# A change to a kernel

A Trainium2 kernel in raw Bass. Each change is traced through the code before it is run; then its result is given, and at the end why.

## The inputs

From the reference program:

~~~python
kernel_name = 'mk_cond_resid_d2_seqx_r2_c85c95'
~~~

The reference program's inputs, by name, type and shape:

~~~text
x: float32 [8, 512, 512]
cond_1024: float32 [8, 512]
L0_cond_base_layer: float32 [512, 512]
L0_cond_w1: float32 [512, 512]
L0_cond_b1: float32 [512]
L0_cond_w2: float32 [512, 8192]
L0_cond_b2: float32 [8192]
L0_cond_ln_g: float32 [512]
L0_cond_ln_b: float32 [512]
L1_cond_router_W: float32 [1024, 8]
L1_cond_router_bias: float32 [8]
L1_cond_w1: float32 [512, 1024]
L1_cond_w3: float32 [512, 1024]
L1_cond_w2: float32 [1024, 512]
L1_cond_W1e: float32 [8, 512, 512]
L1_cond_W2e: float32 [8, 512, 512]
~~~

## The kernel

This version passes the check below. Parts that the changes do not touch are left out, as marked.

~~~python
from contextlib import ExitStack
import concourse.bass as bass
from concourse import mybir
ALU = mybir.AluOpType
ACT = mybir.ActivationFunctionType
F32 = mybir.dt.float32
F32R = mybir.dt.float32r
I32 = mybir.dt.int32
U32 = mybir.dt.uint32
AX = mybir.AxisListType.X
ds = bass.ds
P = 128
TOPK = 2
LN_EPS = 1e-5
GATE_EPS = 1e-9
CH = 512
ROW, EROW, LAST = range(3)
COLS = 3
def build(nc, x, cond, base, cw1, cb1, cw2, cb2, ln_g, ln_b, rw, rb, w1, w3, w2, w1e, w2e, out):
    NB, T, D = x.shape
    KC = D // P
    TT = T // P
    HS = w1.shape[1]
    HC = HS // P
    E, _, HE = w1e.shape
    RK = cw2.shape[1] // (2 * D)
    N = NB * T
    NT = N // P
    GR = TT * P
    REGION = N + GR
    QC = 256
# ... lines 32 to 37 stand in the diff
    EARLY = 2
    CC = P * RK
    LOADS = cw2.shape[1] // CC
    RING = 3
    LOW, SCORES, STACK = 32, 64, 96
    KS = 72
    GB = 2
    GT = GB * TT
    NG = NB // GB
    NF = NB - 2
    HELD, KEPT = 0, 1
    F0 = 2
    xwh_d = nc.dram_tensor("xwh_d", (P, D), F32R, kind="Internal").ap()
    xwl_d = nc.dram_tensor("xwl_d", (P, D), F32R, kind="Internal").ap()
    x1_d = nc.dram_tensor("x1_d", (N, D), F32, kind="Internal").ap()
    xs_d = nc.dram_tensor("xs_d", (E * REGION, D), F32, kind="Internal").ap()
    tab_d = nc.dram_tensor("tab_d", (TAB, COLS), I32, kind="Internal").ap()
    ys_d = nc.dram_tensor("ys_d", (GROUPS_MAX * GR, D), F32, kind="Internal").ap()
    x_view = x.rearrange("b (t p) d -> p (b t) d", p=P)
    x1_view = x1_d.rearrange("(n p) d -> p n d", p=P)
    out_view = out.rearrange("b (t p) d -> p (b t) d", p=P)
    w1e_view = w1e.rearrange("e (k p) n -> p (e k) n", p=P)
    w2e_view = w2e.rearrange("e (k p) n -> p (e k) n", p=P)
    cw2_view = cw2.rearrange("(k p) n -> p k n", p=P)
    cb2_view = cb2.rearrange("(a k p r) -> p a k r", a=2, k=KC, p=P)
    xwh_rows = xwh_d.rearrange("(r a b) n -> a b r n", a=2, b=NB)
    xwl_rows = xwl_d.rearrange("(r a b) n -> a b r n", a=2, b=NB)
    def row_bc(v, parts):
        return v.rearrange("(a n) -> a n", a=1).broadcast_to([parts, v.shape[0]])
    with ExitStack() as ctx:
        def sb(name, shape, dt=F32, where=ctx):
            return where.enter_context(nc.sbuf_tensor(name, shape, dt))
        def sem(name):
            return ctx.enter_context(nc.semaphore(name))
        M = [ctx.enter_context(nc.psum_tensor(f"M{i}", [P, CH], F32)) for i in range(4)]
        K = [ctx.enter_context(nc.psum_tensor(f"K{i}", [P, CH], F32)) for i in range(2)]
        L = ctx.enter_context(nc.psum_tensor("L", [P, CH], F32))
        Rb = ctx.enter_context(nc.psum_tensor("Rb", [P, CH], F32))
        U = K
        V = [L, Rb]
        G = K + V
        def base_bank(b, t):
            n = b * TT + t
            return M[n % 2] if b == 1 else M[n % 4]
        CP = M[2:4]
        WP, TP, SP_, XWP = M[2], M[3], L, Rb
        with ExitStack() as st:
            w2c = sb("w2c", [P, RING, KC, CC], F32, st)
            with ExitStack() as z:
                w1c = sb("w1c", [P, KC, D], F32, z)
            baseT = sb("baseT", [P, KC, D], F32, st)
            hTz = sb("hTz", [P, KC, 4, 4 * RK], F32, st)
            actT = sb("actT", [P, 2, KC, 8], F32, st)
            b2v = sb("b2v", [P, 2, KC, RK], F32, st)
            b2rep = sb("b2rep", [P, KC, P], F32, st)
            bmask = sb("bmask", [P, NB], F32, st)
            Gm = sb("Gm", [P, NB, E], F32, st)
            XTB = sb("XTB", [P, KC, RK, 2, NB], F32, st)
        with ExitStack() as st:
            sb("up_hold", [P, 3, KC, HS], F32, st)
            x1tok3 = sb("x1tok3", [P, TT, D], F32, st)
            x1tok4 = sb("x1tok4", [P, TT, D], F32, st)
        xtok_b = w2c[:, 0, 2:4, :].rearrange("p k (u d) -> p (k u) d", u=2)
        w13h = sb("w13h", [P, 2, HS // QC, KC, QC], F32R)
        w13l = sb("w13l", [P, 2, HS // QC, KC, QC], F32R)
        with ExitStack() as st:
            bh = sb("bh", [P, KC, D], F32R, st)
            bl = sb("bl", [P, KC, D], F32R, st)
# ... lines 106 to 117 left out
        pos_all = sb("pos_all", [P, NT * TOPK])
        pos_int = sb("pos_int", [P, NT * TOPK], I32)
        ypos = sb("ypos", [P, NT * TOPK], I32)
        gate_all = sb("gate_all", [P, NT * TOPK])
        pos_fix = sb("pos_fix", [P, TT * TOPK], I32)
        gate_fix = sb("gate_fix", [P, TT * TOPK])
# ... lines 124 to 130 left out
        with ExitStack() as st:
# ... lines 132 to 137 left out
            msk = sb("msk", [P, GT, TOPK, E], F32, st)
            tk = sb("tk", [P, GT, TOPK, E], F32, st)
            sg = sb("sg", [P, GT * TOPK], F32, st)
# ... lines 141 to 146 left out
        step = sb("step", [P, NT * TOPK])
        slots = sb("slots", [P, NT * TOPK])
# ... lines 149 to 199 left out
        x1tok = [x1tok0, x1tok1, x1tok2, x1tok3, x1tok4, x1tok5, x1tok6, x1tok7]
# ... lines 201 to 211 left out
        with ExitStack() as st:
            xres = sb("xres", [P, TT, D], F32, st)
            total = sb("total", [P, TT, D], F32, st)
            x1raw = sb("x1raw", [P, KC, TT, P], F32, st)
            xq = sb("xq", [P, TT, 4, P], F32, st)
            sb("sum_hold", [P, 5, CH * 2], F32, st)
            yb = sb("yb", [P, TT * TOPK, D], F32, st)
        small_in = sem("small_in")
        net_in = sem("net_in")
        late_in = sem("late_in")
        w2c_in = [sem(f"w2c_in{i}") for i in range(RING)]
        wraw_in = [sem(f"wraw_in{i}") for i in range(2)]
        base_in = [sem(f"base_in{k}") for k in range(KC)]
        consts = sem("consts")
        waited = {e.engine: sem(f"waited_{n}") for n, e in
                  (("sp", nc.sync), ("pool", nc.gpsimd), ("dve", nc.vector), ("act", nc.scalar), ("pe", nc.tensor))}
        d0 = sem("d0")
        p0 = sem("p0")
        a0 = sem("a0")
        diag = sem("diag")
        base_hi = sem("base_hi")
        base_lo = sem("base_lo")
        b2_f = sem("b2_f")
        b2_ps = sem("b2_ps")
        bias_sb = sem("bias_sb")
        bt_ps = sem("bt_ps")
        bt_sb = sem("bt_sb")
        masked = sem("masked")
        cond_ps = sem("cond_ps")
        xw_f = sem("xw_f")
        xw_hi = sem("xw_hi")
        xw_lo = sem("xw_lo")
        xw_out = sem("xw_out")
        xwt_ps = sem("xwt_ps")
        xtb_sb = sem("xtb_sb")
        g_ps = sem("g_ps")
        g_sb = sem("g_sb")
        weff_ps = sem("weff_ps")
        sa_hi = sem("sa_hi")
        sa_lo = sem("sa_lo")
        sb_in = [sem(f"sb_in{i}") for i in range(2)]
        wsh = sem("wsh")
        wsl = sem("wsl")
        x_in = [sem(f"x_in{t}") for t in range(TT)]
        xb_in = [sem(f"xb_in{t}") for t in range(TT)]
        xt_ps = sem("xt_ps")
        xt_hi = sem("xt_hi")
        xt_lo = sem("xt_lo")
        main_ps = sem("main_ps")
        base_sb = sem("base_sb")
        s_ps = sem("s_ps")
        s_hi = sem("s_hi")
        s_lo = sem("s_lo")
        zt_sb = sem("zt_sb")
        corr_ps = sem("corr_ps")
        corr_f = sem("corr_f")
        held_in = sem("held_in")
        held_turned = sem("held_turned")
        tok_sb = sem("tok_sb")
        z_sb = sem("z_sb")
        ez = sem("ez")
        dr = sem("dr")
        masks = sem("masks")
        rank_ps = sem("rank_ps")
        ranks_rd = sem("ranks_rd")
        pos_rdy = sem("pos_rdy")
        x1_hi = sem("x1_hi")
        x1_lo = sem("x1_lo")
        held_hi = sem("held_hi")
        held_lo = sem("held_lo")
        held_sum = sem("held_sum")
        x1_out = [sem(f"x1_out{b}") for b in range(NB)]
        scat = [sem(f"scat{b}") for b in range(NB)]
        kept_in = sem("kept_in")
        kept_turned = sem("kept_turned")
        pads = sem("pads")
        pad_out = sem("pad_out")
        tabs = sem("tabs")
        dt_ = sem("dt")
        dy = sem("dy")
        ys_zero = sem("ys_zero")
        class Ffn:
            def __init__(self, tag):
                self.u_ps = sem(f"u_ps_{tag}")
                self.v_ps = sem(f"v_ps_{tag}")
                self.silu = sem(f"silu_{tag}")
                self.g_f = sem(f"g_f_{tag}")
                self.g_hi = sem(f"g_hi_{tag}")
                self.g_lo = sem(f"g_lo_{tag}")
                self.o_ps = sem(f"o_ps_{tag}")
                self.sum_ps = sem(f"sum_ps_{tag}")
        S, F = Ffn("s"), Ffn("f")
        gates = sem("gates")
        tab_out = sem("tab_out")
        tab_in = sem("tab_in")
        xr_in = sem("xr_in")
        xt_f = sem("xt_f")
        xg_hi = sem("xg_hi")
        xg_lo = sem("xg_lo")
        e1_in = sem("e1_in")
        e2_in = sem("e2_in")
        e1_hi = sem("e1_hi")
        e1_lo = sem("e1_lo")
        e2_hi = sem("e2_hi")
        e2_lo = sem("e2_lo")
        h_ps = sem("h_ps")
        h_g = sem("h_g")
        ht_hi = sem("ht_hi")
        ht_lo = sem("ht_lo")
        y_ps = sem("y_ps")
        y_sb = sem("y_sb")
        y_out = [sem(f"y_out{i}") for i in range(2)]
        xq_in = sem("xq_in")
        xq_turned = sem("xq_turned")
        xres_in = sem("xres_in")
        xf_hi = sem("xf_hi")
        xf_lo = sem("xf_lo")
        pos_f = sem("pos_f")
        y_in = sem("y_in")
        gate_f = sem("gate_f")
        acc = sem("acc")
        comb = sem("comb")
        out_st = sem("out_st")
        block = ctx.enter_context(nc.Block())
        D_VAR, D_AE, D_AET, D_HPRE, D_HT, D_TBS, D_TB = 3, 8, 9, 10, 14, 16, 17
        X_AFTER = {1: 0, 2: 1, 4: 2, 5: 3}
        X_LATE = {1: 0, 2: 1, 4: 2, 6: 3}
        LATE = range(EARLY + 1, NB - 1)
        def turned_at(b):
            return X_LATE if b in LATE else X_AFTER
        def closed_at(b):
            return {3: 0, 4: 1, 6: 2, 7: 3} if b in LATE else {2 * t + 1: t for t in range(TT)}
        def x_home(b):
            if b >= 3 and b % 2 == 1:
                return xtok_b, xb_in, (b - 3) // 2
            return xtok, x_in, b if b < 3 else b // 2 + 1
        K_USES = [("x", 0, 0), ("x", 0, 1), ("x", 0, 3)] + [("x", b, t) for b in range(1, NB) for t in range(TT)]
        K_AT = {u: n for n, u in enumerate(K_USES)}
        def k_bank(kind, b, t):
            if (kind, b, t) == ("x", 0, 2):
                return Rb
            return K[K_AT[kind, b, t] % 2]
        def k_free(eng, kind, b, t):
            n = K_AT[kind, b, t] - 2
            if n >= 0:
                was, wb, wt = K_USES[n]
                eng.wait_ge(xt_lo, wb * TT + wt + 1)
        def s_bank(b):
            return Rb if b == 1 else L
        def kept(eng, n):
            eng.wait_ge(*((base_sb, n + 1) if n < EARLY * TT else (tok_sb, n - EARLY * TT + 1)))
        def x1_ready(eng, b):
            eng.wait_ge(*((corr_f, b * TT + TT) if b < EARLY else (tok_sb, (b - EARLY) * TT + TT)))
        def corrected(eng, b):
            eng.wait_ge(corr_ps if b < EARLY else main_ps, b * TT + TT)
        def tok_left(eng, b):
            eng.wait_ge(scat[b], 16 * TT * TOPK)
            eng.wait_ge(x1_out[b], 16)
        def value(eng, col, at_, hi, lo=0):
            alone(eng)
            return eng.value_load(tab_i[0:1, ds(at_ * COLS + col, 1)], min_val=lo, max_val=hi)
        H_FREE, Y_FREE, YO_FREE = 2, KC, 16
        def groups(eng, body):
            last = value(eng, LAST, 0, GROUPS_MAX - 1, 1)
            with eng.Fori(0, last) as g:
                body(g, g + 1)
            body(last, None)
            return last
        def alone(eng):
            eng.sem_inc(waited[eng.engine], 1)
        def acc_before(m):
            return m * (2 * TT) if isinstance(m, int) and m <= 1 else m * (2 * TT) - TT
        def first(b):
            return isinstance(b, int) and b == 0
        def up_piece(i, quarter):
            return 3 * quarter + i
        def down_piece(quarter):
            return 3 * quarter + 2
        def piece_of(w13, w2x, n):
            if n % 3 < 2:
                return w13[:, n % 3, n // 3].rearrange("p k c -> p (k c)")
            return w2x[:, n // 3 * 2:n // 3 * 2 + 2].rearrange("p k n -> p (k n)")
        def before(eng, ffn, b, h, none):
            if h >= 2:
                eng.wait_ge(ffn.o_ps, b * (HC - 1) + (h - 1))
            elif not none:
                eng.wait_ge(*((ffn.o_ps, b * (HC - 1)) if h == 0 else (ffn.sum_ps, b * TT)))
        def ffn_act(act, ffn, b, none, after={}, amid={}):
            for h in range(HC):
                n = b * HC + h
                act.wait_ge(ffn.u_ps, n + 1)
                if h >= 2 or not none:
                    act.wait_ge(ffn.g_lo, n - 1)
                nc.scalar.activation(slf[:, h % 2], U[h % 2][:], ACT.Silu).then_inc(ffn.silu, 1)
                if h in amid:
                    amid[h]()
                act.wait_ge(ffn.g_f, n + 1)
                before(act, ffn, b, h, none)
                nc.scalar.copy(gTh[:, h % 2], slf[:, h % 2]).then_inc(ffn.g_hi, 1)
                if h in after:
                    after[h]()
        def ffn_dve(dve, ffn, b, after={}, amid={}):
            for h in range(HC):
                n = b * HC + h
                dve.wait_ge(ffn.silu, n + 1)
                dve.wait_ge(ffn.v_ps, n + 1)
                nc.vector.tensor_tensor(slf[:, h % 2], V[h % 2][:], slf[:, h % 2], ALU.mult).then_inc(ffn.g_f, 1)
                if h in amid:
                    amid[h]()
                dve.wait_ge(ffn.g_hi, n + 1)
                nc.vector.tensor_tensor(gTl[:, h % 2], slf[:, h % 2], gTh[:, h % 2].bitcast(F32),
                                        ALU.subtract).then_inc(ffn.g_lo, 1)
                if h in after:
                    after[h]()
        def load_piece(sp, n):
            if n > 1:
                sp.wait_ge(wsh, n - 1)
                sp.wait_ge(wsl, n - 1)
            if n % 3 < 2:
                src = (w1, w3)[n % 3].rearrange("(k p) c -> p k c", p=P)[:, :, n // 3 * QC:(n // 3 + 1) * QC]
                dst = wraw[n % 2][:].rearrange("p (k c) -> p k c", k=KC)
            else:
                src = w2.rearrange("(k p) n -> p k n", p=P)[:, n // 3 * 2:n // 3 * 2 + 2, :]
                dst = wraw[n % 2][:].rearrange("p (k c) -> p k c", k=2)
            sp.dma_start(dst, src).then_inc(wraw_in[n % 2], 16)
        def ranks(g):
            if g == NG - 1:
                return M[TT - 1][:, 0:(GT + 1) * E]
# ... lines 440 to 445 left out
        def _(sp):
# ... lines 447 to 463 left out
                else:
                    sp.wait_ge(xt_ps, (b - (1 if b < 3 else 2)) * TT + t + 1)
                sp.dma_start(home[:, t], x_view[:, b * TT + t, :]).then_inc(landed[t], 16)
            def store_tok(b):
                x1_ready(sp, b)
                sp.dma_start(x1_view[:, b * TT:(b + 1) * TT, :], x1tok[b][:]).then_inc(x1_out[b], 16)
            def store_held():
                sp.dma_start(x1_view[:, HELD * TT:(HELD + 1) * TT, :], x1tok[HELD][:]).then_inc(x1_out[HELD], 16)
            def quarters(b):
                return x1_d[ds(b * T, T), :].rearrange("(n t) (j f) -> j t n f", t=32, j=4)
            load_net(0)
            for t in range(TT):
                load_x(1, t)
            load_net(1)
            for dst, src in ((b2v[:, 0], cb2_view[:, 0]),
                             (b2v[:, 1], cb2_view[:, 1]),
                             (rbias[:], row_bc(rb, P))):
                sp.dma_start(dst, src).then_inc(late_in, 16)
            for n in range(2, 6):
                load_net(n)
            for t in range(TT):
                load_x(2, t)
            for n in range(6, LOADS):
                load_net(n)
            for b in (3, 4):
                for t in range(TT):
                    load_x(b, t)
            store_tok(0)
            store_tok(1)
            for b in range(EARLY, NB):
                if b > EARLY:
                    store_tok(b - 1)
                if b == 5:
                    tok_left(sp, HELD)
                    tok_left(sp, KEPT)
                    for j in range(4):
                        sp.dma_start(heldq[32 * j:32 * j + 32].rearrange("p t i f -> p (t i) f"), quarters(HELD)[j]
                                     ).then_inc(held_in, 16)
                if b == 4:
                    load_piece(sp, 0)
                if b == 6:
                    sp.wait_ge(main_ps, b * TT)
                    load_piece(sp, 1)
                for t in range(TT):
                    if b + 3 < NB:
                        load_x(b + 3, t)
            load_piece(sp, 2)
            load_piece(sp, 3)
            store_tok(NB - 1)
            load_piece(sp, 4)
            sp.wait_ge(main_ps, NB * TT)
            for j in range(4):
                sp.dma_start(keptq[32 * j:32 * j + 32].rearrange("p t i f -> p (t i) f"), quarters(KEPT)[j]
                             ).then_inc(kept_in, 16)
            for n in range(5, PIECES):
                load_piece(sp, n)
            pad_src = zeros[:].unsqueeze(1).broadcast_to([P, GR * D // (P * P), P])
            def fill_pads(e):
                alone(sp)
                row = sp.value_load(padi[0:1, ds(e, 1)], min_val=0, max_val=E * REGION - GR)
                sp.dma_start(xs_d[ds(row, GR), :].rearrange("(p r) (k c) -> p (r k) c", p=P, c=P), pad_src).then_inc(pad_out, 16)
            sp.wait_ge(pads, 1)
            with sp.Fori(0, E) as e:
                fill_pads(e)
            sp.wait_ge(tabs, 1)
            sp.dma_start(tab_d, tabi[0:TAB]).then_inc(tab_out, 16)
            sp.wait_ge(tab_out, 16)
            sp.dma_start(tab_i[:], tab_d.rearrange("(a p) c -> a (p c)", a=1)).then_inc(tab_in, 16)
            sp.wait_ge(tab_in, 16)
            for b in range(NB):
                if b != HELD:
                    tok_left(sp, b)
            sp.wait_ge(scat[HELD], 16 * TT * TOPK)
            sp.wait_ge(wsl, PIECES)
            sp.wait_ge(held_lo, TT)
            sp.wait_ge(x1_lo, KC)
            sp.wait_ge(S.v_ps, HC)
            sp.sem_inc(y_out[0], YO_FREE)
            sp.sem_inc(y_out[1], YO_FREE)
            def load_e1(g):
                row = value(sp, EROW, g, (E - 1) * KC)
                sp.dma_start(e1raw[:], w1e_view[:, ds(row, KC), :]).then_inc(e1_in, 16)
            def load_e2(g):
                row = value(sp, EROW, g, (E - 1) * KC)
                sp.dma_start(e2raw[:], w2e_view[:, ds(row, KC), :]).then_inc(e2_in, 16)
            def load_rows(g):
                row = value(sp, ROW, g, E * REGION - GR)
                rows = xs_d[ds(row, GR), :].rearrange("(n t) (j f) -> j t n f", t=32, j=4)
                for j in range(4):
                    sp.dma_start(xr[32 * j:32 * j + 32].rearrange("p t i f -> p (t i) f"), rows[j]).then_inc(xr_in, 16)
            def store_y(g, s):
                sp.wait_ge(y_sb, g * TT + (2 * s + 2 + Y_FREE))
                alone(sp)
                sp.dma_start(ys_d[ds(g * GR + s * (GR // 2), GR // 2), :].rearrange("(t p) d -> p t d", p=P),
                             yo[:, 2 * s:2 * s + 2]).then_inc(y_out[s], 16)
            load_e1(0)
            load_e2(0)
            sp.wait_ge(pad_out, 16 * E)
            load_rows(0)
            sp.wait_ge(held_sum, TT)
            store_held()
            sp.wait_ge(xt_f, TT)
            load_rows(1)
            sp.wait_ge(e1_lo, KC)
            load_e1(1)
            def load_group(g):
                sp.wait_ge(e2_lo, g * KC + KC)
                load_e2(g + 1)
                sp.wait_ge(xt_f, g * TT + 2 * TT)
                load_rows(g + 2)
                sp.wait_ge(e1_lo, g * KC + 2 * KC)
                load_e1(g + 2)
                store_y(g, 0)
                store_y(g, 1)
            last = value(sp, LAST, 0, GROUPS_MAX - 1, SURE - 1)
            with sp.Fori(0, GROUPS_MAX - SURE) as g:
                load_group(g)
                alone(sp)
                sp.dma_start(ys_d[ds(g * GR + SURE * GR, GR), :].rearrange("(p r) (k c) -> p (r k) c", p=P, c=P), pad_src
                             ).then_inc(ys_zero, 16)
            sp.wait_ge(ys_zero, 16 * (GROUPS_MAX - SURE))
            with sp.Fori(GROUPS_MAX - SURE, last - 1) as g:
                load_group(g)
            sp.wait_ge(e2_lo, last * KC)
            load_e2(last)
            store_y(last - 1, 0)
            store_y(last - 1, 1)
            sp.wait_ge(xt_f, last * TT + TT)
            alone(sp)
            sp.dma_start(xres[:], x1_view[:, KEPT * TT:(KEPT + 1) * TT, :]).then_inc(xres_in, 16)
            sp.wait_ge(h_ps, last * KC + KC)
            sp.wait_ge(xg_lo, last * TT + TT)
            def load_quarters(b):
                alone(sp)
                rows = quarters(b + F0)
                for j in range(4):
                    sp.dma_start(xq[32 * j:32 * j + 32].rearrange("p t i f -> p (t i) f"), rows[j]).then_inc(xq_in, 16)
            load_quarters(0)
            store_y(last, 0)
            store_y(last, 1)
            sp.wait_ge(acc, TT)
            sp.wait_ge(x1_out[HELD], 32)
            sp.dma_start(xres[:], x1_view[:, HELD * TT:(HELD + 1) * TT, :]).then_inc(xres_in, 16)
            sp.wait_ge(xq_turned, TT)
            load_quarters(1)
# ... lines 609 to 613 left out
            sp.dma_start(out_view[:, HELD * TT:(HELD + 1) * TT, :], total[:]).then_inc(out_st, 16)
            def fblock(b, ends):
                sp.wait_ge(acc, acc_before(b + 1) + TT)
                alone(sp)
                sp.dma_start(xres[:], x1_view[:, ds(b * TT + F0 * TT, TT), :]).then_inc(xres_in, 16)
                if not ends:
                    sp.wait_ge(xq_turned, b * TT + TT)
                    load_quarters(b + 1)
                sp.wait_ge(comb, (b + 2) * TT)
                alone(sp)
                sp.dma_start(out_view[:, ds(b * TT + (F0 - 1) * TT, TT), :], total[:]).then_inc(out_st, 16)
                for t in range(TT if ends else 0):
                    sp.wait_ge(comb, (b + 2) * TT + t + 1)
                    sp.dma_start(out_view[:, (b + F0) * TT + t:(b + F0) * TT + t + 1, :], total[:, t:t + 1]).then_inc(out_st, 16)
            with sp.Fori(1, NF - 1) as b:
                fblock(b, False)
            fblock(NF - 1, True)
            sp.wait_ge(out_st, 16 * (NB - 1 + TT))
        @block.gpsimd
        def _(pool):
            nc.gpsimd.memset(ident[:], 0.0).then_inc(consts, 1)
            nc.gpsimd.memset(ones[:], 1.0).then_inc(consts, 1)
            pool.wait_ge(consts, 2)
            nc.gpsimd.affine_select(out=ident[:], in_=ident[:], compare_op=ALU.not_equal, fill=1.0, base=0,
                                    pattern=[[-1, P]], channel_multiplier=1).then_inc(consts, 1)
            pool.wait_ge(base_lo, KC)
            nc.gpsimd.affine_select(out=upper[:], in_=ones[:], compare_op=ALU.is_gt, fill=0.0, base=0,
                                    pattern=[[1, P]], channel_multiplier=-1).then_inc(consts, 1)
            nc.gpsimd.iota(iota8[:], pattern=[[1, E]], base=0, channel_multiplier=0,
                           allow_small_or_imprecise_dtypes=True).then_inc(consts, 1)
            nc.gpsimd.iota(iotap[:], pattern=[[1, 1]], base=0, channel_multiplier=1,
                           allow_small_or_imprecise_dtypes=True).then_inc(consts, 1)
            nc.gpsimd.memset(zeros[:], 0.0).then_inc(consts, 1)
            nc.gpsimd.memset(hTz[:], 0.0).then_inc(consts, 1)
            nc.gpsimd.memset(SA[:].bitcast(F32), 0.0).then_inc(consts, 1)
            nc.gpsimd.memset(SB[:].bitcast(F32), 0.0).then_inc(consts, 1)
            nc.gpsimd.memset(XTB[:], 0.0).then_inc(consts, 1)
            nc.gpsimd.memset(stk[:].bitcast(F32), 0.0).then_inc(consts, 1)
            nc.gpsimd.memset(mkE[:], 0.0).then_inc(consts, 1)
            nc.gpsimd.memset(keep[:], 1.0).then_inc(consts, 1)
            pool.wait_ge(consts, 14)
            nc.gpsimd.memset(keep[:, :, 0:1], 0.0).then_inc(consts, 1)
            pool.wait_ge(late_in, 16 * 3)
            for k in range(KC):
                nc.gpsimd.tensor_copy(
                    b2rep[:, k].rearrange("p (r a b) -> p r a b", r=RK, a=2),
                    b2v[:, :, k].rearrange("p a r -> p r a").unsqueeze(3).broadcast_to([P, RK, 2, NB])).then_inc(b2_f, 1)
            def load_factors(b):
                i = b % 2
                if b >= 2:
                    corrected(pool, b - 2)
                alone(pool)
                for rows, src in (((0, RK), xwh_rows), ((RK, 2 * RK), xwh_rows), ((2 * RK, 3 * RK), xwl_rows),
                                  ((LOW, LOW + RK), xwh_rows)):
                    pool.dma_start(SB[rows[0]:rows[1], i], src[1, b]).then_inc(sb_in[i], 16)
            pool.wait_ge(xw_hi, 1)
            alone(pool)
            pool.dma_start(xwh_d, XWh[:]).then_inc(xw_out, 16)
            pool.wait_ge(xw_lo, 1)
            alone(pool)
            pool.dma_start(xwl_d, XWl[:]).then_inc(xw_out, 16)
            pool.wait_ge(consts, 15)
            pool.wait_ge(xw_out, 32)
            for b in range(5):
                load_factors(b)
            for b in range(NB):
                if b in (2, 3, 4):
                    load_factors(b + 3)
                pool.wait_ge(pos_rdy, b // GB + 1)
                x1_ready(pool, b)
                alone(pool)
# ... lines 685 to 690 stand in the diff
            pool.wait_ge(tab_in, 16)
            last = value(pool, LAST, 0, GROUPS_MAX - 1, 1)
            pool.wait_ge(tabs, 3)
            pool.wait_ge(ys_zero, 16 * (GROUPS_MAX - SURE))
            for s in range(2):
                pool.wait_ge(y_out[s], last * 16 + (16 + YO_FREE))
            pool.wait_ge(y_ps, last * TT + (TT + Y_FREE))
            alone(pool)
            def gather(b, m):
                nc.gpsimd.tensor_copy(pos_fix[:], ypos[:, ds(b * (TT * TOPK), TT * TOPK)]).then_inc(pos_f, 1)
                pool.wait_ge(pos_f, m + 1)
                if not (isinstance(m, int) and m == 0):
                    pool.wait_ge(comb, m * TT)
                alone(pool)
                for c in range(TT * TOPK):
                    pool.indirect_dma_start(
                        out=yb[:, c, :], out_offset=None, in_=ys_d,
                        in_offset=bass.IndirectOffsetOnAxis(ap=pos_fix[:, c:c + 1].bitcast(U32), axis=0)
                    ).then_inc(y_in, 16)
                pool.wait_ge(y_in, (m + 1) * (16 * TT * TOPK))
            gather(KEPT, 0)
            gather(HELD, 1)
            with pool.Fori(0, NF) as b:
                gather(b + F0, b + 2)
        @block.scalar
        def _(act):
            def cut_piece(i):
                act.wait_ge(wraw_in[i % 2], 16 * (i // 2 + 1))
                nc.scalar.copy(piece_of(w13h, w2h, i), wraw[i % 2][:]).then_inc(wsh, 1)
            def xt_hi_(b, t):
                act.wait_ge(xt_ps, b * TT + t + 1)
                if b >= 3 and t == 0:
                    act.wait_ge(s_ps, b - 2)
                    act.wait_ge(main_ps, (b - 3) * TT + TT)
                nc.scalar.copy(xT[b % 3][0][:, :, t * P:(t + 1) * P],
                               k_bank("x", b, t)[:].rearrange("p (c n) -> p c n", c=KC)).then_inc(xt_hi, 1)
            def held_hi_(t):
                act.wait_ge(held_turned, t + 1)
                if t == 0:
                    act.wait_ge(main_ps, (NB - 1) * TT)
                nc.scalar.copy(heldh[:, :, t * P:(t + 1) * P], heldT[:, :, t]).then_inc(held_hi, 1)
            def keep_tok(b, t):
                act.wait_ge(main_ps, b * TT + t + 1)
                if b == 2:
                    act.wait_ge(xw_out, 32)
                nc.scalar.copy(x1tok[b][:, t], base_bank(b, t)[:]).then_inc(base_sb if b < EARLY else tok_sb, 1)
            def st_hi(b):
                act.wait_ge(s_ps, b + 1)
                if b > 0:
                    corrected(act, b - 1)
                nc.scalar.copy(stk[0:LOW + RK], s_bank(b)[0:LOW + RK, :]).then_inc(s_hi, 1)
            def exp_scores(g):
                act.wait_ge(z_sb, g + 1)
                nc.scalar.activation(ex[:], zx[:], ACT.Exp, scale=-1.0).then_inc(ez, 1)
            act.wait_ge(d0, D_VAR)
            nc.scalar.activation(stats[:, 9:10], stats[:, 8:9], ACT.Sqrt).then_inc(a0, 1)
            for k in range(KC):
                xt_hi_(0, k)
                act.wait_ge(diag, k + 1)
                nc.scalar.copy(bh[:, k].rearrange("p (j c f) -> p c j f", j=4, c=KC),
                               basep[:, k].rearrange("p (c j f) -> p c j f", j=4, c=KC)).then_inc(base_hi, 1)
            act.wait_ge(d0, D_HPRE)
            nc.scalar.activation(hpT[:], hpT[:], ACT.Gelu).then_inc(a0, 1)
            for t in range(TT):
                keep_tok(0, t)
            for t in range(TT):
                xt_hi_(1, t)
            act.wait_ge(b2_ps, 1)
            nc.scalar.copy(biasXW[:], TP[:]).then_inc(bias_sb, 1)
            def keep_turned(o):
                act.wait_ge(bt_ps, o + 1)
# ... lines 762 to 933 left out
        def gate_weights(dve):
# ... lines 935 to 940 left out
            gall = gate_all[:].rearrange("p (t k) -> p t k", k=TOPK)
# ... lines 942 to 950 left out
            link(tt(gall, gall, r.unsqueeze(2).broadcast_to([P, NT, TOPK]), ALU.mult))
            link(tt(gall, gall, h.unsqueeze(2).broadcast_to([P, NT, TOPK]), ALU.add))
        @block.vector
        def _(dve):
# ... lines 955 to 989 left out
            def add_low(b, t):
                dve.wait_ge(corr_ps, b * TT + t + 1)
                dve.wait_ge(base_sb, b * TT + t + 1)
                tt(x1tok[b][:, t], CP[(b * TT + t) % 2][:], x1tok[b][:, t], ALU.add).then_inc(corr_f, 1)
# ... lines 994 to 1099 left out
            def mark(g):
                link_r(nc.vector.tensor_copy(mx[:], mi[:]))
                link_r(tt(msk[:], iota8[:].unsqueeze(1).unsqueeze(1).broadcast_to([P, GT, TOPK, E]),
                          mx[:, :, 0:TOPK].unsqueeze(3).broadcast_to([P, GT, TOPK, E]), ALU.is_equal))
# ... lines 1104 to 1107 left out
            def weigh(g):
                link_r(tt(tk[:], msk[:], sx[:].unsqueeze(2).broadcast_to([P, GT, TOPK, E]), ALU.mult))
                link_r(nc.vector.tensor_reduce(
                    gate_all[:, g * GT * TOPK:(g + 1) * GT * TOPK].rearrange("p (t k) -> p t k", k=TOPK),
                    tk[:], AX, ALU.add))
            def places(g):
# ... lines 1114 to 1118 left out
                link_r(tt(tk[:], msk[:], at[:, :, 0:GT].rearrange("p e t -> p t e").unsqueeze(2)
                          .broadcast_to([P, GT, TOPK, E]), ALU.mult))
                link_r(nc.vector.tensor_reduce(sg[:].rearrange("p (t k) -> p t k", k=TOPK), tk[:], AX, ALU.add))
                cols = slice(g * GT * TOPK, (g + 1) * GT * TOPK)
# ... lines 1123 to 1138 left out
            add_low(1, 2)
            add_low(1, 3)
            add_condition(0)
            for b in range(EARLY, NB):
                if b not in LATE:
                    st_lo(b)
                    turn(b)
                for h in range(2 * TT):
                    if h in turned_at(b):
                        if b + 1 < NB:
                            xt_lo_(b + 1, turned_at(b)[h])
                        else:
                            held_lo_(X_AFTER[h])
                    if b in LATE and h == 1:
                        st_lo(b)
                        turn(b)
                    if b == 6 and h in X_AFTER:
                        turn_held(X_AFTER[h])
                    if b % 2 == 1 and h == (3 if b in LATE else 2):
                        add_condition(b // 2)
                    if h == (6 if b in LATE else 5) and (b == EARLY or b % 2 == 1):
                        choose(b // 2 if b > EARLY else 0)
                        mark(b // 2 if b > EARLY else 0)
                        weigh(b // 2 if b > EARLY else 0)
                    if (b, h) in PIECE_AT:
                        cut_piece(PIECE_AT[b, h])
                    if h == 4 and b in RANK_IN:
                        places(RANK_IN.index(b))
            cut_piece(2)
            def last_places():
                places(NG - 1)
                nc.vector.tensor_copy(padi[:], taken[:]).then_inc(pads, 1)
            def turn_kept():
                dve.wait_ge(kept_in, 64)
                for t in range(TT):
                    nc.vector.transpose(keptT[:, :, t].rearrange("p c (i n) -> p i c n", i=4),
                                        keptq[:, t].rearrange("p i (c f) -> p i c f", c=KC)).then_inc(kept_turned, 1)
            def cut_kept():
                for c in range(KC):
                    dve.wait_ge(x1_hi, c + 1)
                    tt(x1l[:, c], keptT[:, c].rearrange("p t n -> p (t n)"), x1h[:, c].bitcast(F32),
                       ALU.subtract).then_inc(x1_lo, 1)
            def turn_rows(g, t):
                dve.wait_ge(xr_in, g * 64 + 64)
                if not (first(g) and t < 2):
                    dve.wait_ge(xg_lo, g * TT + (t - 1))
                nc.vector.transpose(xt[:, t % 2].rearrange("p c (i n) -> p i c n", i=4),
                                    xr[:, t].rearrange("p i (c f) -> p i c f", c=KC)).then_inc(xt_f, 1)
            def cut_x(g, t):
                dve.wait_ge(xg_hi, g * TT + t + 1)
                cols = slice(t * P, (t + 1) * P)
                tt(x1l[:, :, cols], xt[:, t % 2], x1h[:, :, cols].bitcast(F32), ALU.subtract).then_inc(xg_lo, 1)
            def cut_e1(g, m):
                dve.wait_ge(e1_hi, g * KC + m + 1)
                cols = slice(m * P, (m + 1) * P)
                tt(e1l[:, :, cols], e1raw[:, :, cols], e1h[:, :, cols].bitcast(F32),
                   ALU.subtract).then_inc(e1_lo, 1)
            def cut_e2(g, m):
                dve.wait_ge(e2_hi, g * KC + m + 1)
                tt(e2l[:, m], e2raw[:, m], e2h[:, m].bitcast(F32), ALU.subtract).then_inc(e2_lo, 1)
            def cut_h(g, m):
                dve.wait_ge(ht_hi, g * KC + m + 1)
                tt(hTl[:, m], hg[:, m % 2], hTh[:, m].bitcast(F32), ALU.subtract).then_inc(ht_lo, 1)
            after = {h: lambda h=h: [cut_piece(n) for n in PIECE_AFTER[h]] for h in PIECE_AFTER}
            between = {5: turn_kept, 6: cut_kept}
            for h in between:
                after[h] = lambda h=h, was=after.get(h, lambda: None): (was(), between[h]())
            after[0] = lambda was=after[0]: (last_places(), was())
            after[7] = lambda: (tables(dve), rows_in_ys(dve), gate_weights(dve))
            ffn_dve(dve, S, 0, after)
            i = HELD
            dve.wait_ge(scat[i], 16 * TT * TOPK)
            dve.wait_ge(x1_out[i], 16)
            for t in range(TT):
                dve.wait_ge(S.sum_ps, t + 1)
                for j in range(4):
                    own = x1tok[i][:, t].rearrange("p (j c f) -> p j c f", j=4, c=KC)[:, j]
                    ins = nc.vector.scalar_tensor_tensor(
                        out=own, in0=M[t][:].rearrange("p (c j f) -> p j c f", j=4, c=KC)[:, j], scalar=1.0 / 3,
                        in1=own, op0=ALU.mult, op1=ALU.add)
                ins.then_inc(held_sum, 1)
            first_rows = {HC - 1: lambda: (cut_x(0, 0), turn_rows(0, 2), cut_x(0, 1), turn_rows(0, 3))}
            first_e1 = {2: lambda: (cut_e1(0, 0), cut_e1(0, 1)), 3: lambda: (cut_e1(0, 2), cut_e1(0, 3)),
                        5: lambda: (turn_rows(0, 0), turn_rows(0, 1))}
            ffn_dve(dve, S, 1, first_e1, first_rows)
            dve.wait_ge(tab_in, 16)
            cut_x(0, 2)
            cut_x(0, 3)
            dve.wait_ge(x1_out[HELD], 32)
            dve.sem_inc(ht_lo, H_FREE)
            def pass_group(g, n):
                cut_e2(g, 0)
                cut_e2(g, 1)
                cut_h(g, 0)
                cut_e2(g, 2)
                cut_e2(g, 3)
                cut_h(g, 1)
                if n is not None:
                    turn_rows(n, 0)
                    cut_e1(n, 0)
                    turn_rows(n, 1)
                    cut_e1(n, 1)
                cut_h(g, 2)
                if n is not None:
                    cut_e1(n, 2)
                cut_h(g, 3)
                if n is not None:
                    cut_e1(n, 3)
                    cut_x(n, 0)
                    turn_rows(n, 2)
                    cut_x(n, 1)
                    turn_rows(n, 3)
                    cut_x(n, 2)
                    cut_x(n, 3)
            last = groups(dve, pass_group)
            def prepare(b, m):
                nc.vector.tensor_copy(gate_fix[:], gate_all[:, ds(b * (TT * TOPK), TT * TOPK)]).then_inc(gate_f, 1)
                dve.wait_ge(gate_f, m + 1)
                dve.wait_ge(xres_in, m * 16 + 16)
                if not first(m):
                    dve.wait_ge(out_st, m * 16)
            def fused(t, part, scale, n, done_):
                if n is not None:
                    dve.wait_ge(acc, n)
                    ins = nc.vector.scalar_tensor_tensor(out=total[:, t], in0=part, scalar=scale, in1=total[:, t],
                                                         op0=ALU.mult, op1=ALU.add)
                else:
                    for j in range(4):
                        ins = nc.vector.scalar_tensor_tensor(
                            out=total[:, t].rearrange("p (c j f) -> p j c f", j=4, c=KC)[:, j],
                            in0=part.rearrange("p (c j f) -> p j c f", j=4, c=KC)[:, j], scalar=scale,
                            in1=xres[:, t].rearrange("p (j c f) -> p j c f", j=4, c=KC)[:, j],
                            op0=ALU.mult, op1=ALU.add)
                ins.then_inc(done_, 1)
            def add_shared(t, of, n, done_):
                if isinstance(of, int) and of == 0:
                    dve.wait_ge(S.sum_ps, TT + t + 1)
                else:
                    dve.wait_ge(F.sum_ps, of * TT - 2 * TT + (t + 1))
                fused(t, M[t][:], 1.0 / 3, n, done_)
            def add_expert(t, k, n, done_):
                c = t * TOPK + k
                fused(t, yb[:, c], gate_fix[:, c:c + 1], n, done_)
# ... lines 1282 to 1285 left out
            def end_sum(m):
                dve.wait_ge(y_in, m * (16 * TT * TOPK) + 16 * TT * TOPK)
                for k in range(TOPK):
                    for t in range(TT):
                        add_expert(t, k, acc_before(m) + (k * TT + t + 1), acc if k == 0 else comb)
            def whole_sum(b, m, ends):
                prepare(b, m)
                dve.wait_ge(y_in, (m + 1) * (16 * TT * TOPK))
                for k in range(TOPK):
# ... lines 1295 to 1311 left out
            ffn_dve(dve, F, 0, {2: lambda: end_sum(0), 3: lambda: turn_block(1), 5: lambda: whole_sum(HELD, 1, comb)})
# ... lines 1313 to 1322 left out
        def _(pe):
# ... lines 1324 to 1339 left out
            def base_half(b, t, half):
                n = b * TT + t
                bank, (xh, xl) = base_bank(b, t), xT[b % 3]
                if half == 0:
# ... lines 1344 to 1346 left out
                    elif b == 2:
# ... lines 1348 to 1660 left out
~~~

## The check

Each version is built for the chip and then run in the instruction-level simulator with its race detector on. The run must end, and the outputs must be finite and agree with the reference within bounds. A version can fail by a data race, a semaphore race, a deadlock, NaN or inf, wrong values, a read of memory that it has not written, or a refusal by the build. The simulator fills memory that was never written with NaN and refuses most reads of bytes that still belong to an earlier tile. The race detector takes semaphore waits and drains, with what follows from them, as order. Queue order serves between TensorE's matmuls and transposes, except in the row-tile case below; on another engine it does not order a compute instruction's write after an earlier compute instruction's read, whatever the distance. It also counts as data races, when nothing orders them, two engines on one PSUM bank and 32-partition quadrant, reads included; two matmuls from different row tiles of one tiling mode into one bank and quadrant; and two Pool instructions in which different Q7 cores both read or both write the same 16 partitions, the cores being counted from each operand's start partition. A wait on an engine's compute instruction covers its earlier compute instructions. Most reads of SBUF or PSUM bytes last written under another tensor's name are refused, padding included.

## Change 1, to the kernel above

~~~diff
--- before.py
+++ after.py
@@ -32,6 +32,7 @@
     PIECE = KC * QC
     PIECES = (2 * KC * HS + HC * D) // PIECE
     GROUPS_MAX = (N * TOPK + E * (GR - 1)) // GR
+    FLYING = 2
     SURE = N * TOPK // GR
     TAB = -(-(GROUPS_MAX + 1) // 8) * 8
     assert NB == 8 and T == D == HE == CH and TT == KC == 4 and E == 8 and HS == 1024 and RK == 8
@@ -685,6 +686,10 @@
                 for t in range(TT):
                     for k in range(TOPK):
                         c = (b * TT + t) * TOPK + k
+                        if t * TOPK + k >= FLYING:
+                            pool.wait_ge(scat[b], 16 * (t * TOPK + k - FLYING + 1))
+                        elif b > 0:
+                            pool.wait_ge(scat[b - 1], 16 * (TT * TOPK + t * TOPK + k - FLYING + 1))
                         pool.indirect_dma_start(
                             out=xs_d, out_offset=bass.IndirectOffsetOnAxis(ap=pos_int[:, c:c + 1].bitcast(U32), axis=0),
                             in_=x1tok[b][:, t, :], in_offset=None).then_inc(scat[b], 16)
~~~

### Trace

1. The diff, hunk by hunk.
 - Hunk 1 adds the Python constant `FLYING = 2` in `build`. It touches no memory, and no printed line uses the name for anything else.
 - Hunk 2, in the Pool scatter loop, adds `pool.wait_ge` on `scat[b]`, or on `scat[b - 1]` when b > 0, before each indirect DMA. Operands, offsets and increments of the DMA are unchanged.

2. The loop by hand. With TT = 4 and TOPK = 2, let i = t*TOPK + k run 0..7. Each DMA adds 16 to `scat[b]`, which ends at 128.
 - b = 0: i = 0 and 1 have no wait. i = 2 waits `scat[0]` >= 16, i = 3 waits 32, and i = 7 waits 96.
 - b = 3: i = 0 waits `scat[2]` >= 16*(8+0-2+1) = 112, i = 1 waits `scat[2]` >= 128, and i = 2 waits `scat[3]` >= 16.
 - b = 7: i = 0 waits `scat[6]` >= 112, and i = 7 waits `scat[7]` >= 96.

3. Can a wait never be met? At i = 2, DMAs 0 and 1 are already issued and bring 32 in all, against 16 asked. At i = 7, seven DMAs are issued (112) against 96. At the head of batch b, all eight of b-1 are issued (128) against 112 or 128. Each wait asks only for DMAs issued earlier on this queue. Those DMAs read `x1tok[b]` and `pos_int`, made ready before the loop by `pool.wait_ge(pos_rdy, b // GB + 1)` and `x1_ready(pool, b)`, and they need nothing later from Pool. The delayed `load_factors(b + 3)` follows only finite transfers. No deadlock comes from the new lines.

4. Indices: `scat[b - 1]` is reached only under `elif b > 0`, so there is no wrap to `scat[-1]`. `scat` has NB = 8 members, and the build has nothing new to refuse: a semaphore wait on Pool is already used throughout.

5. Which increments can meet each wait? Before b = 0, i = 2, the queue holds DMA 0 and DMA 1, both with `.then_inc(scat[b], 16)`, and nothing stands between their issues. The wait is `scat[0]` >= 16. Does it mean that DMA 0 landed? The Trainium skill, in the page on DMA bandwidth and descriptors, states that the 16 SDMA engines finish independently, each posting +1. With two DMAs in flight on one semaphore, early increments of the later fill the count of the earlier. So 9 from DMA 0 and 7 from DMA 1 meet 16 with neither complete. One queue does not cure this: the same page says that nothing orders DMAs across the engines.

6. Does an earlier wait narrow it? At i = 3 the wait is 32. DMAs 0, 1 and 2 are issued, 48 in all, so 32 can come from any mixture of three, because the wait at 16 proved no particular DMA complete. At b = 1, i = 0, the wait is 112 out of a possible 128, again short of all issued. Only the wait for 128 (b > 0, i = 1) covers every increment of its semaphore. The suspicion stands: seven waits across each later batch boundary and body, six in batch 0, are of this kind.

7. Does the older code wait on such partial counts anywhere printed? `tok_left` waits 16*TT*TOPK = 128, everything on `scat[b]`. `gather` waits `y_in` at (m+1)*128 before the next batch of gathers is issued. `xr_in` is asked at g*64+64, and `load_rows(1)` is issued only after `sp.wait_ge(xt_f, TT)`, itself behind the first 64. `wraw_in`, `x_in`, `y_out` and `sb_in` are split by slot. Each printed wait takes all increments issued up to an ordered point; the new ones depart from that.

8. Does the weak wait also expose data? The source `x1tok[b]` is released only through full counts, among them `tok_left` on SP and the `scat[i]` wait on Vector. The destination rows of `xs_d` are read after `tok_left(sp, b)` for every b except HELD, whose full `scat[HELD]` wait follows. The new waits guard no buffer and remove no order, so no new data race or wrong value follows. Later full waits at 128 remain sound. The lines computing `pos_int` are left out, but the change does not alter them.

9. Weighing: no hang, no operand fault and no data change is found. The one fault is certain on every schedule as a property of the program: the first bad wait is b = 0, i = 2, `scat[0]` >= 16 with DMAs 0 and 1 both outstanding on that semaphore. The forecast is that the race detector reports a semaphore race there, although the numbers themselves would be right.

Verdict before the run: it fails with a semaphore race (chance of passing: 5 in 100).

### Result

The version failed with a semaphore race.

~~~text
SemaphoreRace: Pool (I-875) waits for semaphore $188 scat0 >= 16, which can be met by Pool (I-869) (incremented it to 16) and also by Pool (I-872) (incremented it to 32): on hardware the wait may pass after either.
~~~

## Trying a fix

Step 5 found it: I-869 and I-872 are DMAs 0 and 1 of batch 0, and I-875 is the wait for `scat0` >= 16. Each wait must count every increment already issued, so DMAs go in pairs; the `scat[b - 1]` wait for 112 needs the same cure.

~~~diff
--- before.py
+++ after.py
@@ -687,8 +687,10 @@
                     for k in range(TOPK):
                         c = (b * TT + t) * TOPK + k
-                        if t * TOPK + k >= FLYING:
-                            pool.wait_ge(scat[b], 16 * (t * TOPK + k - FLYING + 1))
-                        elif b > 0:
-                            pool.wait_ge(scat[b - 1], 16 * (TT * TOPK + t * TOPK + k - FLYING + 1))
+                        if t * TOPK + k > 0 and (t * TOPK + k) % FLYING == 0:
+                            pool.wait_ge(scat[b], 16 * (t * TOPK + k))
+                            alone(pool)
+                        elif t * TOPK + k == 0 and b > 0:
+                            pool.wait_ge(scat[b - 1], 16 * TT * TOPK)
+                            alone(pool)
                         pool.indirect_dma_start(
                             out=xs_d, out_offset=bass.IndirectOffsetOnAxis(ap=pos_int[:, c:c + 1].bitcast(U32), axis=0),
~~~

The waits become 32, 64 and 96 inside a batch and 128 on the previous one, each the total issued so far on its semaphore. Later increments are issued behind the wait, and at most two scatters are outstanding. The added `alone(pool)` follows the pattern of Pool's other DMAs behind waits and only raises a `waited` count. Every awaited DMA is already queued, so a deadlock is unlikely; left-out lines are the remaining small risk. Chance of passing: 93 in 100.

The patched version passed the check.

The pass confirms that counting everything issued removes the semaphore race; the patched version was not run on a chip. It adds more order than needed: scatter i = 2 now also waits for i = 1, so the rolling window of two is given up. "Each wait must count every increment already issued" is too strong: an uncounted increment ordered after the counted ones is safe. No run shows `alone(pool)` was needed.

## Why change 1 failed

By the Trainium skill's DMA page, engines finish independently, so a partial count on a shared semaphore names no DMA. An uncounted increment is safe when ordered after the wait or after the counted ones. Before the change, the printed waits on `scat` asked for all 128.

On a chip the wait could pass early, as the skill page says, but it guards no buffer, and the consumers' 128 waits remain full. By the code, only the limit of two in flight would be lost; not run.

The trace in hindsight. Step 5 decided it, and the message names exactly its wait and increments. Step 1 says a wait stands "before each indirect DMA"; step 2 rightly leaves i = 0 and 1 of batch 0 without one. Step 6's count agrees: six weak waits in batch 0 (i = 2 to 7) and seven in each later batch (i = 0 at 112 of 128, and i = 2 to 7), with i = 1 at 128 being full. The failing run stopped at the first, so it reported none of the later ones; the patched version keeps none of them. Step 9's "the numbers themselves would be right" was not tested on the unpatched change. Step 8 noted that the lines computing `pos_int` are left out, and the finding did not rest on them.

To carry over. When a throttle is added to a stream of DMAs, compare each awaited count with all increments issued so far on that semaphore: a smaller count names no particular DMA when their completions are unordered, so either await everything issued or give each DMA in flight its own semaphore.
